# A change to a kernel

A Trainium2 kernel in Tile. Each change is traced through the code before it is run; then its result is given, and at the end why.

## The inputs

The reference program's inputs, by name, type and shape:

~~~text
L0_attn_x: float32 [2, 512, 512]
L0_attn_Wq: float32 [4096, 512]
L0_attn_Wk: float32 [1024, 512]
L0_attn_Wv: float32 [1024, 512]
L0_attn_Wo: float32 [512, 4096]
L0_attn_q_norm_w: float32 [128]
L0_attn_k_norm_w: float32 [128]
L0_ffn_gate_w: int32 [1376, 512]
L0_ffn_gate_s: float32 [1376]
L0_ffn_up_w: int32 [1376, 512]
L0_ffn_up_s: float32 [1376]
L0_ffn_down_w: int32 [512, 1376]
L0_ffn_down_s: float32 [512]
~~~

## The kernel

This version passes the check below.

~~~python
import math
from contextlib import ExitStack
import concourse.bass as bass
import concourse.tile as tile
from concourse import mybir
from concourse.bass import ts
from concourse.masks import make_identity
from concourse._compat import with_exitstack
F32 = mybir.dt.float32
I32 = mybir.dt.int32
AF = mybir.ActivationFunctionType
ALU = mybir.AluOpType
AX = mybir.AxisListType
P = 128
B, S, DM = 2, 512, 512
H, HKV, HD = 32, 8, 128
G = H // HKV
DFF = 1376
T = B * S
NT = T // P
NTB = S // P
NK = DM // P
NF = -(-DFF // P)
RMS_EPS = 1e-6
LN_EPS = 1e-5
NEG_INF = -1e30
MAX_INIT = 3e38
_START = 2 ** (-(2 ** (-(math.log2(H) - 3))))
SLOPES = [_START * _START**i for i in range(H)]
OFF = [i * (i + 1) // 2 * P for i in range(NTB)]
W = [(i + 1) * P for i in range(NTB)]
NS = OFF[-1] + W[-1]
PT_BANKS = [[0], [1, 3], [2]]
PT_OFF = {0: 0, 1: 512, 3: 896, 2: 1024}
@with_exitstack
def post_ln_block(
    ctx: ExitStack,
    tc: tile.TileContext,
    x: bass.AP,
    xt: bass.AP,
    wqt: bass.AP,
    wkt: bass.AP,
    wvt: bass.AP,
    wot: bass.AP,
    qnw: bass.AP,
    knw: bass.AP,
    gwt: bass.AP,
    gs: bass.AP,
    uwt: bass.AP,
    us: bass.AP,
    dwt: bass.AP,
    ds: bass.AP,
    out: bass.AP,
):
    nc = tc.nc
    PSUM = bass.MemoryType.PSUM
    const = ctx.enter_context(tc.tile_pool(name="const", bufs=1))
    small = ctx.enter_context(tc.tile_pool(name="small", bufs=4))
    wst = ctx.enter_context(tc.tile_pool(name="wst", bufs=2))
    ps_mm = ctx.enter_context(tc.tile_pool(name="ps_mm", bufs=2, space=PSUM))
    ps_s = ctx.enter_context(tc.tile_pool(name="ps_s", bufs=2, space=PSUM))
    ps_t = ctx.enter_context(tc.tile_pool(name="ps_t", bufs=2, space=PSUM))
    ps_o = ctx.enter_context(tc.tile_pool(name="ps_o", bufs=2, space=PSUM))
    xT = const.tile([P, NK, T], F32, tag="xT", name="xT")
    y = const.tile([P, NT, DM], F32, tag="y", name="y")
    ident = const.tile([P, P], F32, tag="ident", name="ident")
    make_identity(nc, ident)
    nhalf = const.tile([P, G + 1], F32, tag="nhalf", name="nhalf")
    nc.gpsimd.memset(nhalf, -0.5)
    rel = const.tile([P, S], F32, tag="rel", name="rel")
    nc.gpsimd.iota(
        rel,
        pattern=[[1, S]],
        base=-(S - P),
        channel_multiplier=-1,
        allow_small_or_imprecise_dtypes=True,
    )
    nc.gpsimd.affine_select(
        out=rel,
        in_=rel,
        compare_op=ALU.is_ge,
        fill=NEG_INF,
        base=S - P,
        pattern=[[-1, S]],
        channel_multiplier=1,
    )
    def rsqrt(dst, src, n):
        nc.gpsimd.tensor_tensor(dst, src, nhalf[:, :n], ALU.pow)
    def ffn_weights(fc):
        f0, fw = fc * P, min(P, DFF - fc * P)
        got = []
        for name, src in (("g", gwt), ("u", uwt)):
            wi = wst.tile([P, NK, P], I32, tag=f"w{name}i", name=f"w{name}i_{fc}")
            nc.sync.dma_start(
                wi[:, :, :fw], src[:, f0 : f0 + fw].rearrange("(kc p) f -> p kc f", p=P)
            )
            wf = wst.tile([P, NK, P], F32, tag=f"w{name}f", name=f"w{name}f_{fc}")
            nc.gpsimd.tensor_copy(wf[:, :, :fw], wi[:, :, :fw])
            got.append(wf)
        return got
    def layernorm(dst, src, name):
        stats = small.tile([P, 6], F32, tag="stats", name=f"stats_{name}")
        nc.vector.bn_stats(stats, src)
        mv = small.tile([P, 2], F32, tag="mv", name=f"mv_{name}")
        nc.vector.bn_aggr(mv, stats)
        ve = small.tile([P, 1], F32, tag="ve", name=f"ve_{name}")
        nc.vector.tensor_scalar_add(ve, mv[:, 1:2], LN_EPS)
        rstd = small.tile([P, 1], F32, tag="rstd", name=f"rstd_{name}")
        rsqrt(rstd, ve, 1)
        nc.vector.tensor_scalar(dst, src, mv[:, 0:1], rstd, ALU.subtract, ALU.mult)
    x1T = None
    def norm1(t):
        layernorm(y[:, t, :], y[:, t, :], f"a{t}")
        pt = ps_t.tile([P, NK, P], F32, tag="pt", name=f"ptx_{t}")
        for kc in range(NK):
            nc.tensor.transpose(pt[:, kc, :], y[:, t, ts(kc, P)], ident)
        nc.vector.tensor_copy(x1T[:, :, ts(t, P)], pt)
    with ExitStack() as att:
        wpool = att.enter_context(tc.tile_pool(name="wpool", bufs=2))
        qkv = att.enter_context(tc.tile_pool(name="qkv", bufs=3))
        soft = att.enter_context(tc.tile_pool(name="soft", bufs=3))
        tmp = att.enter_context(tc.tile_pool(name="tmp", bufs=2))
        def load_qkv(g):
            wq = wpool.tile([P, NK, G * HD], F32, tag="wq", name=f"wq_{g}")
            wkv = wpool.tile([P, NK, 2 * HD], F32, tag="wkv", name=f"wkv_{g}")
            nc.sync.dma_start(
                wq, wqt[:, ts(g, G * HD)].rearrange("(kc p) c -> p kc c", p=P)
            )
            for j, src in enumerate((wkt, wvt)):
                nc.sync.dma_start(
                    wkv[:, :, ts(j, HD)],
                    src[:, ts(g, HD)].rearrange("(kc p) c -> p kc c", p=P),
                )
            return wq, wkv
        def load_o(g):
            wo = wpool.tile([P, G, DM], F32, tag="wo", name=f"wo_{g}")
            nc.sync.dma_start(
                wo, wot[ts(g, G * HD), :].rearrange("(h p) c -> p h c", p=P)
            )
            return wo
        for kc in range(NK):
            nc.sync.dma_start(xT[:, kc, :], xt[ts(kc, P), :])
        w_qkv = {0: load_qkv(0)}
        qw = const.tile([P, 1], F32, tag="qw", name="qw")
        kw = const.tile([P, 1], F32, tag="kw", name="kw")
        nc.sync.dma_start(qw, qnw)
        nc.sync.dma_start(kw, knw)
        nc.vector.tensor_scalar_mul(qw, qw, 1.0 / math.sqrt(HD))
        gs_sb = const.tile([P, NF], F32, tag="gs", name="gs_sb")
        us_sb = const.tile([P, NF], F32, tag="us", name="us_sb")
        ds_sb = const.tile([P, DM], F32, tag="ds", name="ds_sb")
        w_o = {}
        tiles = {}
        def project(g, t):
            b, i = divmod(t, NTB)
            if i == 0:
                tiles[g, b] = (
                    qkv.tile([P, G, S], F32, tag="qT", name=f"qT_{g}_{b}"),
                    qkv.tile([P, S], F32, tag="kT", name=f"kT_{g}_{b}"),
                    qkv.tile([P, NTB, HD], F32, tag="v", name=f"v_{g}_{b}"),
                    qkv.tile([P, G, S], F32, tag="aT", name=f"aT_{g}_{b}"),
                )
            qT, kT, v, _ = tiles[g, b]
            wq, wkv = w_qkv[g]
            pq = ps_mm.tile([P, G, HD], F32, tag="mm", name=f"pq_{g}_{t}")
            pkv = ps_mm.tile([P, 2, HD], F32, tag="mm", name=f"pkv_{g}_{t}")
            for ps, w in ((pq, wq), (pkv, wkv)):
                for kc in range(NK):
                    nc.tensor.matmul(
                        ps.rearrange("p h d -> p (h d)"),
                        lhsT=xT[:, kc, ts(t, P)],
                        rhs=w[:, kc, :],
                        start=(kc == 0),
                        stop=(kc == NK - 1),
                    )
            sq = tmp.tile([P, G + 1, HD], F32, tag="sq", name=f"sq_{g}_{t}")
            nc.scalar.activation(sq[:, :G, :], pq, AF.Square)
            nc.scalar.activation(sq[:, G, :], pkv[:, 0, :], AF.Square)
            ms = small.tile([P, G + 1], F32, tag="ms", name=f"ms_{g}_{t}")
            nc.vector.tensor_reduce(ms, sq, AX.X, ALU.add)
            nc.vector.tensor_scalar(ms, ms, 1.0 / HD, RMS_EPS, ALU.mult, ALU.add)
            inv = small.tile([P, G + 1], F32, tag="inv", name=f"inv_{g}_{t}")
            rsqrt(inv, ms, G + 1)
            n = tmp.tile([P, G + 1, HD], F32, tag="n", name=f"n_{g}_{t}")
            nc.vector.tensor_tensor(
                n[:, :G, :], pq, inv[:, :G].unsqueeze(2).to_broadcast([P, G, HD]), ALU.mult
            )
            nc.vector.tensor_scalar_mul(n[:, G, :], pkv[:, 0, :], inv[:, G : G + 1])
            nc.scalar.copy(v[:, i, :], pkv[:, 1, :])
            ptq = ps_t.tile([P, G, P], F32, tag="pt", name=f"ptq_{g}_{t}")
            for h in range(G):
                nc.tensor.transpose(ptq[:, h, :], n[:, h, :], ident)
            nc.scalar.activation(qT[:, :, ts(i, P)], ptq, AF.Copy, scale=qw)
            ptk = ps_t.tile([P, P], F32, tag="pt", name=f"ptk_{g}_{t}")
            nc.tensor.transpose(ptk, n[:, G, :], ident)
            nc.vector.tensor_scalar_mul(kT[:, ts(i, P)], ptk, kw)
        bias = {}
        def attend1(g, b, h):
            qT, kT, _, _ = tiles[g, b]
            if b == 0:
                bh = soft.tile([P, S], F32, tag="bias", name=f"bias_{g}_{h}", bufs=5)
                nc.gpsimd.tensor_scalar(
                    bh, rel, SLOPES[g * G + h], 1.0, ALU.mult, ALU.mult
                )
                bias[h] = bh
            pr = soft.tile([P, NS], F32, tag="pr", name=f"pr_{g}_{b}_{h}")
            nmax = small.tile([P, NTB], F32, tag="nmax", name=f"nmax_{g}_{b}_{h}")
            den = small.tile([P, NTB], F32, tag="den", name=f"den_{g}_{b}_{h}")
            for i in range(NTB):
                sc = ps_s.tile([P, S], F32, tag="sc", name=f"sc_{g}_{b}_{h}_{i}")
                nc.tensor.matmul(
                    sc[:, : W[i]],
                    lhsT=qT[:, h, ts(i, P)],
                    rhs=kT[:, : W[i]],
                    start=True,
                    stop=True,
                )
                row = pr[:, OFF[i] : OFF[i] + W[i]]
                nc.vector.tensor_tensor_reduce(
                    out=row,
                    in0=sc[:, : W[i]],
                    in1=bias[h][:, S - W[i] :],
                    scale=-1.0,
                    scalar=MAX_INIT,
                    op0=ALU.add,
                    op1=ALU.min,
                    accum_out=nmax[:, i : i + 1],
                )
                nc.scalar.activation(
                    row,
                    row,
                    AF.Exp,
                    bias=nmax[:, i : i + 1],
                    scale=-1.0,
                    accum_out=den[:, i : i + 1],
                )
            rden = small.tile([P, NTB], F32, tag="rden", name=f"rden_{g}_{b}_{h}")
            nc.vector.reciprocal(rden, den)
            for i in range(NTB):
                row = pr[:, OFF[i] : OFF[i] + W[i]]
                nc.vector.tensor_scalar_mul(row, row, rden[:, i : i + 1])
            return g, b, h, pr
        def attend2(g, b, h, pr):
            _, _, v, aT = tiles[g, b]
            prT = soft.tile([P, NS], F32, tag="prT", name=f"prT_{g}_{b}_{h}")
            for n, keys in enumerate(PT_BANKS):
                base = PT_OFF[keys[0]]
                pt = ps_t.tile([P, S], F32, tag="pt", name=f"pt_{g}_{b}_{h}_{n}")
                width = 0
                for j in keys:
                    for i in range(j, NTB):
                        nc.tensor.transpose(
                            pt[:, width : width + P],
                            pr[:, OFF[i] + j * P : OFF[i] + (j + 1) * P],
                            ident,
                        )
                        width += P
                if n == 1:
                    nc.vector.tensor_copy(prT[:, base : base + width], pt[:, :width])
                else:
                    nc.scalar.copy(prT[:, base : base + width], pt[:, :width])
            po = ps_o.tile([P, S], F32, tag="po", name=f"pa_{g}_{b}_{h}")
            for j in range(NTB):
                nc.tensor.matmul(
                    po[:, j * P :],
                    lhsT=v[:, j, :],
                    rhs=prT[:, PT_OFF[j] : PT_OFF[j] + S - j * P],
                    start=(j == 0),
                    stop=(j == NTB - 1),
                )
            nc.scalar.copy(aT[:, h, :], po)
        def project_out(g, t):
            b, i = divmod(t, NTB)
            aT = tiles[g, b][3]
            po = ps_o.tile([P, DM], F32, tag="po", name=f"po_{g}_{t}")
            for h in range(G):
                nc.tensor.matmul(
                    po,
                    lhsT=aT[:, h, ts(i, P)],
                    rhs=w_o[g][:, h, :],
                    start=(h == 0),
                    stop=(h == G - 1),
                )
            nc.vector.tensor_tensor(y[:, t, :], y[:, t, :], po, ALU.add)
        for t in range(NT):
            project(0, t)
        nc.sync.dma_start(y, x.rearrange("(t p) c -> p t c", p=P))
        nc.sync.dma_start(gs_sb, gs)
        nc.sync.dma_start(us_sb, us)
        nc.sync.dma_start(ds_sb, ds.to_broadcast([P, DM]))
        pending = None
        for g in range(HKV):
            last = g == HKV - 1
            w_o[g] = load_o(g)
            if not last:
                w_qkv[g + 1] = load_qkv(g + 1)
            else:
                x1T = const.tile([P, NK, T], F32, tag="xT", name="x1T")
                ffn_w = {0: ffn_weights(0), 1: ffn_weights(1)}
            for step in range(NT):
                b, h = divmod(step, G)
                now = attend1(g, b, h)
                if pending is not None:
                    attend2(*pending)
                pending = now
                if g > 0:
                    project_out(g - 1, step)
                if not last:
                    project(g + 1, step)
                elif step >= NTB:
                    project_out(g, step - NTB)
                    norm1(step - NTB)
        attend2(*pending)
        for t in range(NTB, NT):
            project_out(HKV - 1, t)
            norm1(t)
    ffn = ctx.enter_context(tc.tile_pool(name="ffn", bufs=1))
    act = ctx.enter_context(tc.tile_pool(name="act", bufs=3))
    hT = ffn.tile([P, NF, T], F32, tag="hT", name="hT")
    wd = ffn.tile([P, NF, DM], F32, tag="wd", name="wd")
    def down_weights(fc):
        fw = min(P, DFF - fc * P)
        wi = wst.tile([P, DM], I32, tag="wdi", name=f"wdi_{fc}")
        nc.sync.dma_start(wi[:fw, :], dwt[fc * P : fc * P + fw, :])
        nc.gpsimd.tensor_copy(wd[:fw, fc, :], wi[:fw, :])
    for fc in range(NF):
        fw = min(P, DFF - fc * P)
        wg, wu = ffn_w.pop(fc)
        for b in range(B):
            pg = ps_mm.tile([P, S], F32, tag="mm", name=f"pg_{fc}_{b}")
            pu = ps_s.tile([P, S], F32, tag="sc", name=f"pu_{fc}_{b}")
            for ps, w in ((pg, wg), (pu, wu)):
                for kc in range(NK):
                    nc.tensor.matmul(
                        ps[:fw, :],
                        lhsT=w[:, kc, :fw],
                        rhs=x1T[:, kc, ts(b, S)],
                        start=(kc == 0),
                        stop=(kc == NK - 1),
                    )
            sg = act.tile([P, S], F32, tag="sg", name=f"sg_{fc}_{b}")
            gcol, ucol = gs_sb[:fw, fc : fc + 1], us_sb[:fw, fc : fc + 1]
            nc.scalar.activation(sg[:fw, :], pg[:fw, :], AF.Sigmoid, scale=gcol)
            nc.vector.scalar_tensor_tensor(
                sg[:fw, :], pg[:fw, :], gcol, sg[:fw, :], ALU.mult, ALU.mult
            )
            nc.vector.scalar_tensor_tensor(
                hT[:fw, fc, ts(b, S)], pu[:fw, :], ucol, sg[:fw, :], ALU.mult, ALU.mult
            )
        if fc + 2 < NF:
            ffn_w[fc + 2] = ffn_weights(fc + 2)
        down_weights(fc)
    for t in range(NT):
        po = ps_o.tile([P, DM], F32, tag="po", name=f"pd_{t}")
        for fc in range(NF):
            fw = min(P, DFF - fc * P)
            nc.tensor.matmul(
                po,
                lhsT=hT[:fw, fc, ts(t, P)],
                rhs=wd[:fw, fc, :],
                start=(fc == 0),
                stop=(fc == NF - 1),
            )
        z = act.tile([P, DM], F32, tag="z", name=f"z_{t}")
        nc.vector.tensor_tensor(z, po, ds_sb, ALU.mult)
        nc.gpsimd.tensor_add(z, z, y[:, t, :])
        o = act.tile([P, DM], F32, tag="o", name=f"o_{t}")
        layernorm(o, z, f"b{t}")
        nc.sync.dma_start(out[ts(t, P), :], o)
def kernel(**inputs):
    import numpy as np
    import concourse.bacc as bacc
    from concourse.bass_utils import run_bass_kernel_spmd
    a = {k: np.asarray(v) for k, v in inputs.items()}
    x = a["L0_attn_x"].reshape(T, DM)
    def columns(v):
        padded = np.zeros(NF * P, v.dtype)
        padded[:DFF] = v
        return padded.reshape(NF, P).T
    laid_out = {
        "x": x,
        "xt": x.T,
        "wqt": a["L0_attn_Wq"].T,
        "wkt": a["L0_attn_Wk"].T,
        "wvt": a["L0_attn_Wv"].T,
        "wot": a["L0_attn_Wo"].T,
        "qnw": a["L0_attn_q_norm_w"].reshape(HD, 1),
        "knw": a["L0_attn_k_norm_w"].reshape(HD, 1),
        "gwt": a["L0_ffn_gate_w"].T,
        "gs": columns(a["L0_ffn_gate_s"]),
        "uwt": a["L0_ffn_up_w"].T,
        "us": columns(a["L0_ffn_up_s"]),
        "dwt": a["L0_ffn_down_w"].T,
        "ds": a["L0_ffn_down_s"].reshape(1, DM),
    }
    nc = bacc.Bacc("TRN2", target_bir_lowering=False, num_devices=1)
    arrays, args = {}, []
    for name, v in laid_out.items():
        v = np.ascontiguousarray(v)
        arrays[f"in_{name}_dram"] = v
        args.append(
            nc.dram_tensor(
                f"in_{name}_dram", v.shape, mybir.dt.from_np(v.dtype), kind="ExternalInput"
            ).ap()
        )
    args.append(nc.dram_tensor("out_dram", (T, DM), F32, kind="ExternalOutput").ap())
    with tile.TileContext(nc) as tc:
        post_ln_block(tc, *args)
    r = run_bass_kernel_spmd(nc, [arrays], core_ids=[0])
    return r.results[0]["out_dram"].reshape(B, S, DM)
~~~

## The check

Each version is built for the chip and then run in the instruction-level simulator with its race detector on. The run must end, and the outputs must be finite and agree with the reference within bounds. A version can fail by a data race, a semaphore race, a deadlock, NaN or inf, wrong values, a read of memory that it has not written, or a refusal by the build. The simulator fills memory that was never written with NaN and refuses most reads of bytes that still belong to an earlier tile. Tile gives a tile its slot at its first write; tiles of one tag take their slots in the order in which the code first writes them, while other ready work may be reordered; a deadlock over slots is found when the kernel is built.

## Change 1, to the kernel above

~~~diff
--- before.py
+++ after.py
@@ -11,6 +11,7 @@
 AF = mybir.ActivationFunctionType
 ALU = mybir.AluOpType
 AX = mybir.AxisListType
+ENG = mybir.EngineType
 P = 128
 B, S, DM = 2, 512, 512
 H, HKV, HD = 32, 8, 128
@@ -21,17 +22,32 @@
 NTB = S // P
 NK = DM // P
 NF = -(-DFF // P)
+Q = 32
+NQ = P // Q
 RMS_EPS = 1e-6
 LN_EPS = 1e-5
 NEG_INF = -1e30
 MAX_INIT = 3e38
+LEAD = 3
 _START = 2 ** (-(2 ** (-(math.log2(H) - 3))))
 SLOPES = [_START * _START**i for i in range(H)]
-OFF = [i * (i + 1) // 2 * P for i in range(NTB)]
-W = [(i + 1) * P for i in range(NTB)]
-NS = OFF[-1] + W[-1]
-PT_BANKS = [[0], [1, 3], [2]]
-PT_OFF = {0: 0, 1: 512, 3: 896, 2: 1024}
+MM = 512 * 4 / 2.4e3
+TR = 0.107
+def merge(main, fill):
+    total_m = sum(c for c, _ in main) or 1.0
+    total_f = sum(c for c, _ in fill) or 1.0
+    i = j = 0
+    dm = df = 0.0
+    while i < len(main) or j < len(fill):
+        if j >= len(fill) or (i < len(main) and dm / total_m <= df / total_f):
+            c, f = main[i]
+            i += 1
+            dm += c
+        else:
+            c, f = fill[j]
+            j += 1
+            df += c
+        f()
 @with_exitstack
 def post_ln_block(
     ctx: ExitStack,
@@ -54,50 +70,30 @@
 ):
     nc = tc.nc
     PSUM = bass.MemoryType.PSUM
+    ctx.enter_context(
+        tc.manual_schedule(engines={ENG.PE, ENG.DVE, ENG.Activation, ENG.Pool, ENG.SP})
+    )
     const = ctx.enter_context(tc.tile_pool(name="const", bufs=1))
     small = ctx.enter_context(tc.tile_pool(name="small", bufs=4))
     wst = ctx.enter_context(tc.tile_pool(name="wst", bufs=2))
+    act = ctx.enter_context(tc.tile_pool(name="act", bufs=2))
     ps_mm = ctx.enter_context(tc.tile_pool(name="ps_mm", bufs=2, space=PSUM))
     ps_s = ctx.enter_context(tc.tile_pool(name="ps_s", bufs=2, space=PSUM))
     ps_t = ctx.enter_context(tc.tile_pool(name="ps_t", bufs=2, space=PSUM))
     ps_o = ctx.enter_context(tc.tile_pool(name="ps_o", bufs=2, space=PSUM))
-    xT = const.tile([P, NK, T], F32, tag="xT", name="xT")
     y = const.tile([P, NT, DM], F32, tag="y", name="y")
+    xts = ctx.enter_context(tc.tile_pool(name="xts", bufs=B))
+    xT = [xts.tile([P, NK, S], F32, tag="xT", name=f"xT_{b}") for b in range(B)]
+    x1T = {}
+    hT = {0: const.tile([P, NF, S], F32, tag="hT", name="hT_0")}
+    gs_sb = const.tile([P, NF], F32, tag="gs", name="gs_sb")
+    us_sb = const.tile([P, NF], F32, tag="us", name="us_sb")
+    ds_sb = const.tile([P, DM], F32, tag="ds", name="ds_sb")
     ident = const.tile([P, P], F32, tag="ident", name="ident")
-    make_identity(nc, ident)
     nhalf = const.tile([P, G + 1], F32, tag="nhalf", name="nhalf")
-    nc.gpsimd.memset(nhalf, -0.5)
     rel = const.tile([P, S], F32, tag="rel", name="rel")
-    nc.gpsimd.iota(
-        rel,
-        pattern=[[1, S]],
-        base=-(S - P),
-        channel_multiplier=-1,
-        allow_small_or_imprecise_dtypes=True,
-    )
-    nc.gpsimd.affine_select(
-        out=rel,
-        in_=rel,
-        compare_op=ALU.is_ge,
-        fill=NEG_INF,
-        base=S - P,
-        pattern=[[-1, S]],
-        channel_multiplier=1,
-    )
     def rsqrt(dst, src, n):
         nc.gpsimd.tensor_tensor(dst, src, nhalf[:, :n], ALU.pow)
-    def ffn_weights(fc):
-        f0, fw = fc * P, min(P, DFF - fc * P)
-        got = []
-        for name, src in (("g", gwt), ("u", uwt)):
-            wi = wst.tile([P, NK, P], I32, tag=f"w{name}i", name=f"w{name}i_{fc}")
-            nc.sync.dma_start(
-                wi[:, :, :fw], src[:, f0 : f0 + fw].rearrange("(kc p) f -> p kc f", p=P)
-            )
-            wf = wst.tile([P, NK, P], F32, tag=f"w{name}f", name=f"w{name}f_{fc}")
-            nc.gpsimd.tensor_copy(wf[:, :, :fw], wi[:, :, :fw])
-            got.append(wf)
-        return got
     def layernorm(dst, src, name):
         stats = small.tile([P, 6], F32, tag="stats", name=f"stats_{name}")
         nc.vector.bn_stats(stats, src)
@@ -108,263 +104,433 @@
         rstd = small.tile([P, 1], F32, tag="rstd", name=f"rstd_{name}")
         rsqrt(rstd, ve, 1)
         nc.vector.tensor_scalar(dst, src, mv[:, 0:1], rstd, ALU.subtract, ALU.mult)
-    x1T = None
+    def ffn_up(fc, b):
+        f0, fw = fc * P, min(P, DFF - fc * P)
+        got = {}
+        pieces = []
+        def load():
+            for name, src in (("g", gwt), ("u", uwt)):
+                wi = wst.tile([P, NK, P], I32, tag=f"w{name}i", name=f"w{name}i_{fc}_{b}")
+                nc.sync.dma_start(
+                    wi[:, :, :fw], src[:, f0 : f0 + fw].rearrange("(kc p) f -> p kc f", p=P)
+                )
+                wf = wst.tile([P, NK, P], F32, tag=f"w{name}f", name=f"w{name}f_{fc}_{b}")
+                nc.gpsimd.tensor_copy(wf[:, :, :fw], wi[:, :, :fw])
+                got[name] = wf
+        def mm(name, kc):
+            if kc == 0:
+                got["p" + name] = ps_mm.tile([P, S], F32, tag="mm", name=f"p{name}_{fc}_{b}")
+            nc.tensor.matmul(
+                got["p" + name][:fw, :],
+                lhsT=got[name][:, kc, :fw],
+                rhs=x1T[b][:, kc, :],
+                start=(kc == 0),
+                stop=(kc == NK - 1),
+            )
+            if kc < NK - 1:
+                return
+            if name == "g":
+                pg = got["pg"]
+                gcol = gs_sb[:fw, fc : fc + 1]
+                sg = act.tile([P, S], F32, tag="sg", name=f"sg_{fc}_{b}")
+                got["sg"] = sg
+                nc.scalar.activation(sg[:fw, :], pg[:fw, :], AF.Sigmoid, scale=gcol)
+                nc.vector.scalar_tensor_tensor(
+                    sg[:fw, :], pg[:fw, :], gcol, sg[:fw, :], ALU.mult, ALU.mult
+                )
+            else:
+                ucol = us_sb[:fw, fc : fc + 1]
+                nc.vector.scalar_tensor_tensor(
+                    hT[b][:fw, fc, :],
+                    got["pu"][:fw, :],
+                    ucol,
+                    got["sg"][:fw, :],
+                    ALU.mult,
+                    ALU.mult,
+                )
+        for name in ("g", "u"):
+            for kc in range(NK):
+                pieces.append((MM, lambda name=name, kc=kc: mm(name, kc)))
+        return load, pieces
     def norm1(t):
         layernorm(y[:, t, :], y[:, t, :], f"a{t}")
+    def x1_transpose(t):
         pt = ps_t.tile([P, NK, P], F32, tag="pt", name=f"ptx_{t}")
         for kc in range(NK):
             nc.tensor.transpose(pt[:, kc, :], y[:, t, ts(kc, P)], ident)
-        nc.vector.tensor_copy(x1T[:, :, ts(t, P)], pt)
+        b, i = divmod(t, NTB)
+        if i == 0:
+            x1T[b] = xts.tile([P, NK, S], F32, tag="xT", name=f"x1T_{b}")
+        nc.vector.tensor_copy(x1T[b][:, :, ts(i, P)], pt)
+    ups = [(fc, b) for b in range(B) for fc in range(NF)]
+    loaded = {}
+    def load_up(n):
+        if n < len(ups):
+            load, pieces = ffn_up(*ups[n])
+            load()
+            loaded[n] = pieces
+    next_up = 0
+    queue = []
+    def up_pieces(budget):
+        nonlocal next_up, queue
+        got, spent = [], 0.0
+        while spent < budget:
+            if not queue:
+                queue = loaded.pop(next_up)
+                n = next_up
+                next_up += 1
+                c0, f0 = queue[0]
+                def first(f0=f0, n=n):
+                    load_up(n + 2)
+                    f0()
+                queue[0] = (c0, first)
+            got.append(queue.pop(0))
+            spent += got[-1][0]
+        return got
     with ExitStack() as att:
+        xp = att.enter_context(tc.tile_pool(name="xp", bufs=1))
         wpool = att.enter_context(tc.tile_pool(name="wpool", bufs=2))
-        qkv = att.enter_context(tc.tile_pool(name="qkv", bufs=3))
-        soft = att.enter_context(tc.tile_pool(name="soft", bufs=3))
+        kvp = att.enter_context(tc.tile_pool(name="kvp", bufs=4))
+        qp = att.enter_context(tc.tile_pool(name="qp", bufs=LEAD + 2))
+        soft = att.enter_context(tc.tile_pool(name="soft", bufs=2))
         tmp = att.enter_context(tc.tile_pool(name="tmp", bufs=2))
-        def load_qkv(g):
+        qw = xp.tile([P, 1], F32, tag="qw", name="qw")
+        kw = xp.tile([P, 1], F32, tag="kw", name="kw")
+        w_q, w_kv, w_o, bias = {}, {}, {}, {}
+        def load_q(g, split):
             wq = wpool.tile([P, NK, G * HD], F32, tag="wq", name=f"wq_{g}")
+            w_q[g] = wq
+            src = wqt[:, ts(g, G * HD)].rearrange("(kc p) c -> p kc c", p=P)
+            if split:
+                for kc in range(NK):
+                    nc.sync.dma_start(wq[:, kc, :], src[:, kc, :])
+                    nc.sync.dma_start(xT[0][:, kc, :], xt[ts(kc, P), :S])
+            else:
+                nc.sync.dma_start(wq, src)
+        def load_kv(g):
             wkv = wpool.tile([P, NK, 2 * HD], F32, tag="wkv", name=f"wkv_{g}")
-            nc.sync.dma_start(
-                wq, wqt[:, ts(g, G * HD)].rearrange("(kc p) c -> p kc c", p=P)
-            )
+            w_kv[g] = wkv
             for j, src in enumerate((wkt, wvt)):
                 nc.sync.dma_start(
                     wkv[:, :, ts(j, HD)],
                     src[:, ts(g, HD)].rearrange("(kc p) c -> p kc c", p=P),
                 )
-            return wq, wkv
         def load_o(g):
             wo = wpool.tile([P, G, DM], F32, tag="wo", name=f"wo_{g}")
-            nc.sync.dma_start(
-                wo, wot[ts(g, G * HD), :].rearrange("(h p) c -> p h c", p=P)
-            )
-            return wo
-        for kc in range(NK):
-            nc.sync.dma_start(xT[:, kc, :], xt[ts(kc, P), :])
-        w_qkv = {0: load_qkv(0)}
-        qw = const.tile([P, 1], F32, tag="qw", name="qw")
-        kw = const.tile([P, 1], F32, tag="kw", name="kw")
+            w_o[g] = wo
+            nc.sync.dma_start(wo, wot[ts(g, G * HD), :].rearrange("(h p) c -> p h c", p=P))
+        units = [(g, b, i) for g in range(HKV - 2) for b in range(B) for i in range(NTB)]
+        units += [(g, b, i) for b in range(B) for g in (HKV - 2, HKV - 1) for i in range(NTB)]
+        NU = len(units)
+        load_q(0, True)
+        load_kv(0)
         nc.sync.dma_start(qw, qnw)
         nc.sync.dma_start(kw, knw)
+        for kc in range(NK):
+            nc.sync.dma_start(xT[1][:, kc, :], xt[ts(kc, P), S:])
+        load_o(0)
+        nc.sync.dma_start(y, x.rearrange("(t p) c -> p t c", p=P))
+        load_q(1, False)
+        load_kv(1)
+        load_o(1)
+        nc.sync.dma_start(gs_sb, gs)
+        nc.sync.dma_start(us_sb, us)
+        nc.sync.dma_start(ds_sb, ds.to_broadcast([P, DM]))
+        make_identity(nc, ident)
+        nc.gpsimd.memset(nhalf, -0.5)
+        for h in range(G):
+            nc.gpsimd.iota(
+                rel[ts(h, Q), :],
+                pattern=[[1, S]],
+                base=-(S - Q),
+                channel_multiplier=-1,
+                allow_small_or_imprecise_dtypes=True,
+            )
+            nc.gpsimd.affine_select(
+                out=rel[ts(h, Q), :],
+                in_=rel[ts(h, Q), :],
+                compare_op=ALU.is_ge,
+                fill=NEG_INF,
+                base=S - Q,
+                pattern=[[-1, S]],
+                channel_multiplier=1,
+            )
+        pr_of = []
+        for i in range(NTB):
+            pr = xp.tile([P, NQ, (i + 1) * P], F32, tag=f"pr{i}", name=f"pr{i}")
+            nc.vector.memset(pr, 0.0)
+            pr_of.append(pr)
         nc.vector.tensor_scalar_mul(qw, qw, 1.0 / math.sqrt(HD))
-        gs_sb = const.tile([P, NF], F32, tag="gs", name="gs_sb")
-        us_sb = const.tile([P, NF], F32, tag="us", name="us_sb")
-        ds_sb = const.tile([P, DM], F32, tag="ds", name="ds_sb")
-        w_o = {}
-        tiles = {}
-        def project(g, t):
-            b, i = divmod(t, NTB)
-            if i == 0:
-                tiles[g, b] = (
-                    qkv.tile([P, G, S], F32, tag="qT", name=f"qT_{g}_{b}"),
-                    qkv.tile([P, S], F32, tag="kT", name=f"kT_{g}_{b}"),
-                    qkv.tile([P, NTB, HD], F32, tag="v", name=f"v_{g}_{b}"),
-                    qkv.tile([P, G, S], F32, tag="aT", name=f"aT_{g}_{b}"),
-                )
-            qT, kT, v, _ = tiles[g, b]
-            wq, wkv = w_qkv[g]
-            pq = ps_mm.tile([P, G, HD], F32, tag="mm", name=f"pq_{g}_{t}")
-            pkv = ps_mm.tile([P, 2, HD], F32, tag="mm", name=f"pkv_{g}_{t}")
-            for ps, w in ((pq, wq), (pkv, wkv)):
-                for kc in range(NK):
-                    nc.tensor.matmul(
-                        ps.rearrange("p h d -> p (h d)"),
-                        lhsT=xT[:, kc, ts(t, P)],
-                        rhs=w[:, kc, :],
-                        start=(kc == 0),
-                        stop=(kc == NK - 1),
+        def make_bias(g):
+            bg = soft.tile([P, S], F32, tag="bias", name=f"bias_{g}")
+            for h in range(G):
+                nc.gpsimd.tensor_scalar(
+                    bg[ts(h, Q), :], rel[ts(h, Q), :], SLOPES[g * G + h], 1.0, ALU.mult, ALU.mult
+                )
+            bias[g] = bg
+        make_bias(0)
+        tiles, qTs, ns, prs, prTs, pos, aTs = {}, {}, {}, {}, {}, {}, {}
+        def project(u):
+            g, b, i = u
+            t = b * NTB + i
+            key = f"{g}_{t}"
+            ps = {}
+            def mm(name, kc):
+                w = w_q[g] if name == "pq" else w_kv[g]
+                if kc == 0:
+                    ps[name] = ps_mm.tile([P, w.shape[2]], F32, tag="mm", name=f"{name}_{key}")
+                nc.tensor.matmul(
+                    ps[name],
+                    lhsT=xT[b][:, kc, ts(i, P)],
+                    rhs=w[:, kc, :],
+                    start=(kc == 0),
+                    stop=(kc == NK - 1),
+                )
+                if kc < NK - 1:
+                    return
+                if name == "pq":
+                    ps["sq"] = tmp.tile([P, G + 1, HD], F32, tag="sq", name=f"sq_{key}")
+                    nc.scalar.activation(
+                        ps["sq"][:, :G, :], ps["pq"].rearrange("p (h d) -> p h d", h=G), AF.Square
                     )
-            sq = tmp.tile([P, G + 1, HD], F32, tag="sq", name=f"sq_{g}_{t}")
-            nc.scalar.activation(sq[:, :G, :], pq, AF.Square)
-            nc.scalar.activation(sq[:, G, :], pkv[:, 0, :], AF.Square)
-            ms = small.tile([P, G + 1], F32, tag="ms", name=f"ms_{g}_{t}")
-            nc.vector.tensor_reduce(ms, sq, AX.X, ALU.add)
-            nc.vector.tensor_scalar(ms, ms, 1.0 / HD, RMS_EPS, ALU.mult, ALU.add)
-            inv = small.tile([P, G + 1], F32, tag="inv", name=f"inv_{g}_{t}")
-            rsqrt(inv, ms, G + 1)
-            n = tmp.tile([P, G + 1, HD], F32, tag="n", name=f"n_{g}_{t}")
+                else:
+                    finish()
+            def finish():
+                pq = ps["pq"].rearrange("p (h d) -> p h d", h=G)
+                pkv = ps["pkv"].rearrange("p (h d) -> p h d", h=2)
+                sq = ps["sq"]
+                if i == 0:
+                    tiles[g, b] = (
+                        kvp.tile([P, S], F32, tag="kT", name=f"kT_{g}_{b}"),
+                        kvp.tile([P, NTB, HD], F32, tag="v", name=f"v_{g}_{b}"),
+                    )
+                nc.scalar.activation(sq[:, G, :], pkv[:, 0, :], AF.Square)
+                nc.scalar.copy(tiles[g, b][1][:, i, :], pkv[:, 1, :])
+                ms = small.tile([P, G + 1], F32, tag="ms", name=f"ms_{key}")
+                nc.vector.tensor_reduce(ms, sq, AX.X, ALU.add)
+                nc.vector.tensor_scalar(ms, ms, 1.0 / HD, RMS_EPS, ALU.mult, ALU.add)
+                inv = small.tile([P, G + 1], F32, tag="inv", name=f"inv_{key}")
+                rsqrt(inv, ms, G + 1)
+                n = tmp.tile([P, G + 1, HD], F32, tag="n", name=f"n_{key}")
+                ps["inv"], ps["n"] = inv, n
+                ns[u] = ps
+            pieces = [(MM, lambda kc=kc: mm("pq", kc)) for kc in range(NK)]
+            pieces += [(MM / 2, lambda kc=kc: mm("pkv", kc)) for kc in range(NK)]
+            return pieces
+        def normalize_qk(u):
+            g, b, i = u
+            ps = ns[u]
+            pq = ps["pq"].rearrange("p (h d) -> p h d", h=G)
+            pkv = ps["pkv"].rearrange("p (h d) -> p h d", h=2)
+            n, inv = ps["n"], ps["inv"]
             nc.vector.tensor_tensor(
                 n[:, :G, :], pq, inv[:, :G].unsqueeze(2).to_broadcast([P, G, HD]), ALU.mult
             )
             nc.vector.tensor_scalar_mul(n[:, G, :], pkv[:, 0, :], inv[:, G : G + 1])
-            nc.scalar.copy(v[:, i, :], pkv[:, 1, :])
-            ptq = ps_t.tile([P, G, P], F32, tag="pt", name=f"ptq_{g}_{t}")
+        def transpose_qk(u):
+            g, b, i = u
+            n = ns.pop(u)["n"]
+            kT = tiles[g, b][0]
+            ptq = ps_t.tile([P, G, P], F32, tag="pt", name=f"ptq_{g}_{b}_{i}")
             for h in range(G):
                 nc.tensor.transpose(ptq[:, h, :], n[:, h, :], ident)
-            nc.scalar.activation(qT[:, :, ts(i, P)], ptq, AF.Copy, scale=qw)
-            ptk = ps_t.tile([P, P], F32, tag="pt", name=f"ptk_{g}_{t}")
+            qT = qp.tile([P, NQ, G, Q], F32, tag="qT", name=f"qT_{g}_{b}_{i}")
+            qTs[u] = qT
+            nc.scalar.activation(
+                qT,
+                ptq.rearrange("p h (a r) -> p a h r", a=NQ),
+                AF.Copy,
+                scale=qw,
+            )
+            ptk = ps_t.tile([P, P], F32, tag="pt", name=f"ptk_{g}_{b}_{i}")
             nc.tensor.transpose(ptk, n[:, G, :], ident)
             nc.vector.tensor_scalar_mul(kT[:, ts(i, P)], ptk, kw)
-        bias = {}
-        def attend1(g, b, h):
-            qT, kT, _, _ = tiles[g, b]
-            if b == 0:
-                bh = soft.tile([P, S], F32, tag="bias", name=f"bias_{g}_{h}", bufs=5)
-                nc.gpsimd.tensor_scalar(
-                    bh, rel, SLOPES[g * G + h], 1.0, ALU.mult, ALU.mult
-                )
-                bias[h] = bh
-            pr = soft.tile([P, NS], F32, tag="pr", name=f"pr_{g}_{b}_{h}")
-            nmax = small.tile([P, NTB], F32, tag="nmax", name=f"nmax_{g}_{b}_{h}")
-            den = small.tile([P, NTB], F32, tag="den", name=f"den_{g}_{b}_{h}")
-            for i in range(NTB):
-                sc = ps_s.tile([P, S], F32, tag="sc", name=f"sc_{g}_{b}_{h}_{i}")
+        def scores(u):
+            g, b, i = u
+            key = f"{g}_{b}_{i}"
+            got = {}
+            def tile_of(a):
+                w = i * P + (a + 1) * Q
+                if a == 0:
+                    got["nmax"] = small.tile([P, NQ], F32, tag="nmax", name=f"nmax_{key}")
+                    got["den"] = small.tile([P, NQ], F32, tag="den", name=f"den_{key}")
+                sc = ps_s.tile([P, S], F32, tag="sc", name=f"sc_{key}_{a}")
                 nc.tensor.matmul(
-                    sc[:, : W[i]],
-                    lhsT=qT[:, h, ts(i, P)],
-                    rhs=kT[:, : W[i]],
+                    sc[:, :w],
+                    lhsT=qTs[u][:, a, :, :],
+                    rhs=tiles[g, b][0][:, :w],
                     start=True,
                     stop=True,
                 )
-                row = pr[:, OFF[i] : OFF[i] + W[i]]
+                row = pr_of[i][:, a, :w]
                 nc.vector.tensor_tensor_reduce(
                     out=row,
-                    in0=sc[:, : W[i]],
-                    in1=bias[h][:, S - W[i] :],
+                    in0=sc[:, :w],
+                    in1=bias[g][:, S - w :],
                     scale=-1.0,
                     scalar=MAX_INIT,
                     op0=ALU.add,
                     op1=ALU.min,
-                    accum_out=nmax[:, i : i + 1],
+                    accum_out=got["nmax"][:, a : a + 1],
                 )
                 nc.scalar.activation(
                     row,
                     row,
                     AF.Exp,
-                    bias=nmax[:, i : i + 1],
+                    bias=got["nmax"][:, a : a + 1],
                     scale=-1.0,
-                    accum_out=den[:, i : i + 1],
-                )
-            rden = small.tile([P, NTB], F32, tag="rden", name=f"rden_{g}_{b}_{h}")
-            nc.vector.reciprocal(rden, den)
-            for i in range(NTB):
-                row = pr[:, OFF[i] : OFF[i] + W[i]]
-                nc.vector.tensor_scalar_mul(row, row, rden[:, i : i + 1])
-            return g, b, h, pr
-        def attend2(g, b, h, pr):
-            _, _, v, aT = tiles[g, b]
-            prT = soft.tile([P, NS], F32, tag="prT", name=f"prT_{g}_{b}_{h}")
-            for n, keys in enumerate(PT_BANKS):
-                base = PT_OFF[keys[0]]
-                pt = ps_t.tile([P, S], F32, tag="pt", name=f"pt_{g}_{b}_{h}_{n}")
-                width = 0
-                for j in keys:
-                    for i in range(j, NTB):
-                        nc.tensor.transpose(
-                            pt[:, width : width + P],
-                            pr[:, OFF[i] + j * P : OFF[i] + (j + 1) * P],
-                            ident,
+                    accum_out=got["den"][:, a : a + 1],
+                )
+                if a == NQ - 1:
+                    rden = small.tile([P, NQ], F32, tag="rden", name=f"rden_{key}")
+                    nc.vector.reciprocal(rden, got["den"])
+                    for c in range(NQ):
+                        wc = i * P + (c + 1) * Q
+                        rc = pr_of[i][:, c, :wc]
+                        nc.gpsimd.tensor_scalar(
+                            rc, rc, rden[:, c : c + 1], 1.0, ALU.mult, ALU.mult
                         )
-                        width += P
-                if n == 1:
-                    nc.vector.tensor_copy(prT[:, base : base + width], pt[:, :width])
+                    qTs.pop(u)
+            cost = [max(2 * TR, (i * P + (a + 1) * Q) / S * MM) for a in range(NQ)]
+            return [(cost[a], lambda a=a: tile_of(a)) for a in range(NQ)]
+        def transposes(u):
+            g, b, i = u
+            key = f"{g}_{b}_{i}"
+            def block(j):
+                prT = soft.tile([P, S], F32, tag="prT", name=f"prT_{key}_{j}", bufs=NTB + 1)
+                prTs[u, j] = prT
+                pt = ps_t.tile([P, S], F32, tag="pt", name=f"pt_{key}_{j}")
+                for a in range(NQ):
+                    nc.tensor.transpose(pt[:, ts(a, P)], pr_of[i][:, a, ts(j, P)], ident)
+                if j % 2 == 0:
+                    nc.scalar.copy(prT, pt)
                 else:
-                    nc.scalar.copy(prT[:, base : base + width], pt[:, :width])
-            po = ps_o.tile([P, S], F32, tag="po", name=f"pa_{g}_{b}_{h}")
-            for j in range(NTB):
+                    nc.vector.tensor_copy(prT, pt)
+            return [(4 * TR, lambda j=j: block(j)) for j in range(i + 1)]
+        def values(u):
+            g, b, i = u
+            def block(j):
+                if j == 0:
+                    pos[u] = ps_o.tile([P, S], F32, tag="po", name=f"pa_{g}_{b}_{i}")
                 nc.tensor.matmul(
-                    po[:, j * P :],
-                    lhsT=v[:, j, :],
-                    rhs=prT[:, PT_OFF[j] : PT_OFF[j] + S - j * P],
+                    pos[u],
+                    lhsT=tiles[g, b][1][:, j, :],
+                    rhs=prTs.pop((u, j)),
                     start=(j == 0),
-                    stop=(j == NTB - 1),
-                )
-            nc.scalar.copy(aT[:, h, :], po)
-        def project_out(g, t):
-            b, i = divmod(t, NTB)
-            aT = tiles[g, b][3]
-            po = ps_o.tile([P, DM], F32, tag="po", name=f"po_{g}_{t}")
-            for h in range(G):
+                    stop=(j == i),
+                )
+                if j == i:
+                    aT = soft.tile([P, G, P], F32, tag="aT", name=f"aT_{g}_{b}_{i}")
+                    aTs[u] = aT
+                    nc.scalar.copy(
+                        aT.rearrange("p h (a r) -> p a h r", a=NQ),
+                        pos.pop(u).rearrange("p (a h r) -> p a h r", a=NQ, h=G),
+                    )
+            return [(MM, lambda j=j: block(j)) for j in range(i + 1)]
+        def project_out(u):
+            g, b, i = u
+            t = b * NTB + i
+            got = {}
+            def mm(h):
+                if h == 0:
+                    got["po"] = ps_o.tile([P, DM], F32, tag="po", name=f"po_{g}_{t}")
                 nc.tensor.matmul(
-                    po,
-                    lhsT=aT[:, h, ts(i, P)],
+                    got["po"],
+                    lhsT=aTs[u][:, h, :],
                     rhs=w_o[g][:, h, :],
                     start=(h == 0),
                     stop=(h == G - 1),
                 )
-            nc.vector.tensor_tensor(y[:, t, :], y[:, t, :], po, ALU.add)
-        for t in range(NT):
-            project(0, t)
-        nc.sync.dma_start(y, x.rearrange("(t p) c -> p t c", p=P))
-        nc.sync.dma_start(gs_sb, gs)
-        nc.sync.dma_start(us_sb, us)
-        nc.sync.dma_start(ds_sb, ds.to_broadcast([P, DM]))
-        pending = None
-        for g in range(HKV):
-            last = g == HKV - 1
-            w_o[g] = load_o(g)
-            if not last:
-                w_qkv[g + 1] = load_qkv(g + 1)
-            else:
-                x1T = const.tile([P, NK, T], F32, tag="xT", name="x1T")
-                ffn_w = {0: ffn_weights(0), 1: ffn_weights(1)}
-            for step in range(NT):
-                b, h = divmod(step, G)
-                now = attend1(g, b, h)
-                if pending is not None:
-                    attend2(*pending)
-                pending = now
-                if g > 0:
-                    project_out(g - 1, step)
-                if not last:
-                    project(g + 1, step)
-                elif step >= NTB:
-                    project_out(g, step - NTB)
-                    norm1(step - NTB)
-        attend2(*pending)
-        for t in range(NTB, NT):
-            project_out(HKV - 1, t)
-            norm1(t)
+                if h == G - 1:
+                    nc.vector.tensor_tensor(y[:, t, :], y[:, t, :], got["po"], ALU.add)
+                    aTs.pop(u)
+            return [(MM, lambda h=h: mm(h)) for h in range(G)]
+        def run(pieces):
+            for _, f in pieces:
+                f()
+        def qk_pieces(u):
+            return [(0.0, lambda: normalize_qk(u)), (5 * TR, lambda: transpose_qk(u))]
+        for n in range(LEAD):
+            run(project(units[n]))
+            if n > 0:
+                run(qk_pieces(units[n - 1]))
+        started = {}
+        for s in range(NU + 2):
+            main, fill = [], []
+            cur = units[s] if s < NU else None
+            prev = units[s - 1] if 0 < s <= NU else None
+            old = units[s - 2] if 1 < s else None
+            ahead = units[s + LEAD] if s + LEAD < NU else None
+            before = units[s + LEAD - 1] if s + LEAD - 1 < NU else None
+            if cur is not None:
+                g, b, i = cur
+                if b == 0 and i == 0 and g + 1 < HKV:
+                    make_bias(g + 1)
+            if ahead is not None and ahead[1] == 0 and ahead[2] == 0 and ahead[0] > 1:
+                load_q(ahead[0], False)
+                load_kv(ahead[0])
+            if old is not None and old[1] == 0 and old[2] == 0 and old[0] > 1:
+                load_o(old[0])
+            sc = scores(cur) if cur is not None else []
+            tr = transposes(prev) if prev is not None else []
+            va = values(prev) if prev is not None else []
+            while sc or tr:
+                if sc:
+                    main.append(sc.pop(0))
+                if tr:
+                    main.append(tr.pop(0))
+            main += va
+            if old is not None:
+                fill += project_out(old)
+            if before is not None:
+                fill += qk_pieces(before)
+            if ahead is not None:
+                fill += project(ahead)
+            if s >= 3:
+                done = units[s - 3]
+                if done[0] == HKV - 1:
+                    t = done[1] * NTB + done[2]
+                    norm1(t)
+                    fill += [(4 * TR, lambda t=t: x1_transpose(t))]
+            if s == NU - 6:
+                load_up(0)
+                load_up(1)
+            if ahead is None and s >= NU - 2:
+                fill += up_pieces(6.0)
+            merge(main, fill)
+        norm1(NT - 1)
     ffn = ctx.enter_context(tc.tile_pool(name="ffn", bufs=1))
-    act = ctx.enter_context(tc.tile_pool(name="act", bufs=3))
-    hT = ffn.tile([P, NF, T], F32, tag="hT", name="hT")
+    hT[1] = ffn.tile([P, NF, S], F32, tag="hT1", name="hT_1")
     wd = ffn.tile([P, NF, DM], F32, tag="wd", name="wd")
-    def down_weights(fc):
-        fw = min(P, DFF - fc * P)
-        wi = wst.tile([P, DM], I32, tag="wdi", name=f"wdi_{fc}")
-        nc.sync.dma_start(wi[:fw, :], dwt[fc * P : fc * P + fw, :])
-        nc.gpsimd.tensor_copy(wd[:fw, fc, :], wi[:fw, :])
-    for fc in range(NF):
-        fw = min(P, DFF - fc * P)
-        wg, wu = ffn_w.pop(fc)
-        for b in range(B):
-            pg = ps_mm.tile([P, S], F32, tag="mm", name=f"pg_{fc}_{b}")
-            pu = ps_s.tile([P, S], F32, tag="sc", name=f"pu_{fc}_{b}")
-            for ps, w in ((pg, wg), (pu, wu)):
-                for kc in range(NK):
-                    nc.tensor.matmul(
-                        ps[:fw, :],
-                        lhsT=w[:, kc, :fw],
-                        rhs=x1T[:, kc, ts(b, S)],
-                        start=(kc == 0),
-                        stop=(kc == NK - 1),
-                    )
-            sg = act.tile([P, S], F32, tag="sg", name=f"sg_{fc}_{b}")
-            gcol, ucol = gs_sb[:fw, fc : fc + 1], us_sb[:fw, fc : fc + 1]
-            nc.scalar.activation(sg[:fw, :], pg[:fw, :], AF.Sigmoid, scale=gcol)
-            nc.vector.scalar_tensor_tensor(
-                sg[:fw, :], pg[:fw, :], gcol, sg[:fw, :], ALU.mult, ALU.mult
-            )
-            nc.vector.scalar_tensor_tensor(
-                hT[:fw, fc, ts(b, S)], pu[:fw, :], ucol, sg[:fw, :], ALU.mult, ALU.mult
-            )
-        if fc + 2 < NF:
-            ffn_w[fc + 2] = ffn_weights(fc + 2)
-        down_weights(fc)
+    run(up_pieces(3.0))
+    x1_transpose(NT - 1)
+    down = 0
+    while next_up < len(ups):
+        run(up_pieces(2 * NK * MM))
+        if down < NF:
+            fc = down
+            down += 1
+            fw = min(P, DFF - fc * P)
+            wi = ffn.tile([P, DM], I32, tag="wdi", name=f"wdi_{fc}", bufs=2)
+            nc.sync.dma_start(wi[:fw, :], dwt[fc * P : fc * P + fw, :])
+            nc.gpsimd.tensor_copy(wd[:fw, fc, :], wi[:fw, :])
+    run(queue)
     for t in range(NT):
+        b, i = divmod(t, NTB)
         po = ps_o.tile([P, DM], F32, tag="po", name=f"pd_{t}")
         for fc in range(NF):
             fw = min(P, DFF - fc * P)
             nc.tensor.matmul(
                 po,
-                lhsT=hT[:fw, fc, ts(t, P)],
+                lhsT=hT[b][:fw, fc, ts(i, P)],
                 rhs=wd[:fw, fc, :],
                 start=(fc == 0),
                 stop=(fc == NF - 1),
             )
-        z = act.tile([P, DM], F32, tag="z", name=f"z_{t}")
+        z = ffn.tile([P, DM], F32, tag="z", name=f"z_{t}", bufs=2)
         nc.vector.tensor_tensor(z, po, ds_sb, ALU.mult)
         nc.gpsimd.tensor_add(z, z, y[:, t, :])
-        o = act.tile([P, DM], F32, tag="o", name=f"o_{t}")
+        o = ffn.tile([P, DM], F32, tag="o", name=f"o_{t}", bufs=2)
         layernorm(o, z, f"b{t}")
         nc.sync.dma_start(out[ts(t, P), :], o)
 def kernel(**inputs):
~~~

### Trace

1. Hunks in order.
 - Constants: `ENG`, `Q`/`NQ`, `LEAD = 3`, `MM`, `TR` and `merge` are added. `OFF`, `W`, `NS` and the PT tables go.
 - Setup: `tc.manual_schedule` names PE, DVE, Activation, Pool and SP. Pool `xts` (2 slots, tag `xT`) replaces one `xT`. `hT` is split by batch.
 - FFN: `ffn_up` yields a load and 8 matmul pieces. `load_up` and `up_pieces` feed them.
 - Attention: one unit is (g, b, i), with four heads packed as 32-row groups. `pr0..pr3` are persistent and zeroed. `project`, `normalize_qk` and `transpose_qk` are split.
 - Driver: a prologue over `LEAD`, then `NU + 2` merged steps.
 - Tail: remaining up pieces, down weights, down projection.

2. Packing indices. `NQ = 4`. For block a, `w = i*128 + (a+1)*32`, and `in1=bias[g][:, S - w :]`. `rel` on local row r, column c holds c - 480 - r, so key k gives k - (i*128 + a*32) - r, which is key minus query. The affine_select keeps r + 480 - c >= 0, the causal side. `qT[:, a, :, :]` orders columns (h, r), matching `rel[ts(h, Q), :]`. Bias starts at partitions 0, 32, 64 and 96. The packed indexing holds.

3. Are the unwritten parts of `pr` read? For i=0, a=0, w=32, and the transpose reads 128 columns. Columns 32..127 come from `nc.vector.memset(pr, 0.0)`, and every later use of `pr_of[i]` writes exactly the same `:w`, so they stay 0. For i=3, a=3, w=512, the full width. No NaN enters. `nc.gpsimd.tensor_scalar(rc, rc, ...)` works in SBUF only, so the Pool rule against PSUM is met.

4. Output order. `pos` columns are (a, h, r), and the copy writes `aT` viewed as p a h r, which puts query a*32+r of head h at `aT[:, h, a*32+r]`. `project_out` reads `aTs[u][:, h, :]`. The layout agrees.

5. Weights and x. `NU = 48 + 16 = 64`. `load_q(2)` runs when unit 16 is ahead, s=13; `wq_0` was last read by project of unit 7. `load_q(7)` runs at unit 52, s=49; `wq_5` ended with unit 47. `load_o(2)` runs at s=18 after unit 7's output at s=9. `x1T_0` is first written at s=55, after unit 55's projection at s=52, the last with b=0. `x1T_1` comes at s=63 after unit 63's projection at s=60. `bias_7` is made at s=48, after unit 47's scores. These slots are free in order.

6. Space, per partition. Approximately: const 43 KiB, xts 16, wst 16, act 4, xp 20, wpool 40, kvp 16, qp 10, soft 18, tmp 10, plus small statistics: about 195 KiB against about 208. That is more than 5 KiB clear. PSUM has 4 pools × 2 banks = 8.

7. Could the FFN preload stall Pool for ever? At s=62, `first` calls `load_up(2)` before unit 0's first matmul. Pool's copy into `wgf_2` waits for unit 0's g matmuls, and the `wuf_2` copy for its u matmuls. `up_pieces(6.0)` returns 8 pieces (7 pieces cost 5.973), so all of up unit 0 lies in that step. The attention transposes between them use the Pool scaling issued in step 61, before the stalled copy. At s=63, `norm1` is issued before `merge`. PE reaches the releasing matmuls, so no cycle forms there.

8. Steady state of `ps_mm`. A projection needs both slots of tag `mm`: `pq` (one bank) and `pkv` (padded to one bank). Unit u's banks are last read by `normalize_qk(u)`. In step s the fill order is `qk_pieces(before)` and then `project(ahead)`, with `merge` preserving the order inside fill. At s=0: normalize unit 2, then project unit 3. The slots are freed before they are taken.

9. Does the prologue keep that order? Its lines are `run(project(units[n]))` followed by `if n > 0: run(qk_pieces(units[n - 1]))`.
 - n=0: PE writes `pq_0_0` and `pkv_0_0`, filling both slots. `finish` issues on DVE `tensor_reduce(ms, sq, ...)`, then the tensor_scalar, then rsqrt on Pool. No reader in `normalize_qk(unit 0)` is issued yet.
 - n=1: `project(units[1])` comes first. Its first matmul writes `pq_0_1`, the third tile of tag `mm`, and needs `pq_0_0` released. The remaining reader of `pq_0_0` is the `nc.vector.tensor_tensor(n[:, :G, :], pq, ...)` of unit 0, issued later by `qk_pieces(units[0])`.

10. Can DVE run that reader ahead? `finish` of unit 1 places `nc.vector.tensor_reduce(ms, sq, AX.X, ALU.add)` for unit 1 on DVE before unit 0's normalize. That reduce needs `sq_0_1`, written by ACT from `pq_0_1`. The opening `manual_schedule(engines={...})` covers DVE, PE and ACT, so the written order is taken as the engine order; the Trainium skill also gives VectorE a strict FIFO queue, so nothing at run time would move the normalize forward. Its exact builder code is not printed, which leaves a small doubt.

11. The cycle: PE's first matmul of `pq_0_1` waits on DVE's normalize of unit 0; that normalize is behind DVE's reduce of unit 1; the reduce waits for ACT's Square of `pq_0_1`; the Square waits for the same matmul. `pkv_0_0` is held in the same way by `tensor_scalar_mul(n[:, G, :], pkv[:, 0, :], ...)`. Two slots cannot hold the four tiles that this order requires.

12. Weighing. Packing, zero fill, weight slots, x slots and the Pool preload all close. The prologue cycle depends on no timing and is met at the second projection, before any attention result. The forecast is a slot deadlock, expected to be found when the kernel is built. Only a scheduler that still moved unit 0's normalize ahead of unit 1's reduce would avoid it.

Verdict before the run: it deadlocks (chance of passing: 6 in 100).

### Result

The version deadlocked.

~~~text
DeadlockException: Deadlock detected!
Tile pq_0_1_202 (needed by I-203, InstMatmult from kernel.py::282) is waiting for a slot of tag 'mm' of pool 'ps_mm' (bufs=2); all of that tag's slots are held by pkv_0_0_187, pq_0_0_180.
Tile wq_2_1352 (needed by I-1353, InstDMACopy from kernel.py::209) is waiting for a slot of tag 'wq' of pool 'wpool' (bufs=2); all of that tag's slots are held by wq_0_114, wq_1_135.
If the tiles on a line above must be live at the same time, raise bufs= for their tag or give some of them another tag.
  line 573, in kernel: with tile.TileContext(nc) as tc:
~~~

## Trying a fix

Steps 9 to 11 found it: `pq_0_1_202` wants a slot of `ps_mm` tag `mm`, both held by `pq_0_0_180` and `pkv_0_0_187`. The `wq_2_1352` line likely only follows, as `wq_0_114` waits for stalled projections. Each unit must be normalized before the next projection.

~~~diff
--- before.py
+++ after.py
@@ -452,7 +452,7 @@
             return [(0.0, lambda: normalize_qk(u)), (5 * TR, lambda: transpose_qk(u))]
         for n in range(LEAD):
-            run(project(units[n]))
             if n > 0:
                 run(qk_pieces(units[n - 1]))
+            run(project(units[n]))
         started = {}
         for s in range(NU + 2):
~~~

The last readers of `pq` and `pkv` now precede the next projection in program order, as in the main loop; step 0 then normalizes unit 2 before projecting unit 3. No tile or byte is added. The remaining risk is a fault hidden so far: Pool waits in `load_up` on later matmuls of up unit n, yet those matmuls need only earlier Pool work. The other tags release before reuse, so a pass is likely. Chance of passing: 87 in 100.

The patched version passed the check.

The run confirms that the prologue order was the fault; both lines of the message are gone, so the `wq_2` wait was a consequence. The patched version was not run on a chip. It cures the cycle. "must be normalized before the next projection" holds only while projections share the two `mm` slots. `transpose_qk` moves too, though only `normalize_qk` frees `mm` slots, so the prologue gives up projecting ahead of those transposes.

## Why change 1 failed

A tile keeps its slot until its last reader has run, so under a fixed engine order that reader must not stand, on its engine, behind work that waits, directly or through other engines, for the tile that reuses the slot. Being written after that tile is not a fault by itself: `load_up(n + 2)` is written before the matmuls of up unit n that free its slots, and the patched version passes. The slot rule comes from the message; that the written order binds the engines is likely, read from the name `manual_schedule` and the results. Before the change, `project` itself wrote both multiplies, ahead of the next projection.

On a chip. The build stops while the instructions are being ordered, so no program exists and nothing reaches a chip.

The trace in hindsight. The forecast was right. Step 9 decided it and step 11 closed the cycle through DVE and ACT; both hold. Step 10 rested on the unprinted code of `manual_schedule`. The failing run settles its doubt as far as this case goes: no reordering moved unit 0's normalize ahead. The message adds a `wq_2` wait, which step 5 had cleared for the slot order taken alone; the patched version passed with the weight loads untouched, so that wait was only downstream.

To carry over. When a change splits the last readers of a tile into a later stage under a manually ordered schedule, check the prologue separately from the steady loop: count the tiles of the tag first written before those readers are issued against `bufs`. Where they exceed it, see whether a reader, or work that it waits for, stands, in its engine's order, behind work that waits for the new tile; such an order can close a cycle.
